# A change to a kernel

A Trainium2 kernel in raw Bass. Each change is traced through the code before it is run; then its result is given, and at the end why.

## The inputs

From the reference program:

~~~python
kernel_name = 'mk_gnn_preln_d1_gnn_r32_0dda8d'
_drawn_inputs = setup_inputs
def setup_inputs(seed: int=0):
    np.random.seed(seed)
    _w = jnp.asarray
    def _rec_inputs():
        import jax
        import jax.numpy as jnp
        _gk = jax.random.key(seed)
        x = -0.0001006 + 1 * jax.random.normal(jax.random.fold_in(_gk, 1), (3125, 96), jnp.float32)
        _s = jax.random.randint(jax.random.fold_in(_gk, 2), (50000,), 0, 3125, jnp.int32)
        _d = jax.random.randint(jax.random.fold_in(_gk, 3), (50000,), 0, 3125, jnp.int32)
        _loop = jnp.arange(3125, dtype=jnp.int32)
        src = jnp.concatenate([_s, _d, _loop])
        dst = jnp.concatenate([_d, _s, _loop])
        _o = jnp.argsort(dst, stable=True)
        src = src[_o]
        dst = dst[_o]
        edge_attr_17 = jax.random.uniform(jax.random.fold_in(_gk, 11), (103125, 17), jnp.float32, 0.0, 1)
        return (x, src, dst, edge_attr_17)
    x, src, dst, edge_attr_17 = _rec_inputs()
    def _L0_gnn_setup():
        import jax, jax.numpy as jnp
        import numpy as np
        N = 50000
        E = 25000
        D = 96
        ED = 17
        key = jax.random.key(seed)
        ks = jax.random.split(key, 12)
        x = jax.random.normal(ks[0], (N, D), dtype=jnp.float32)
        edge_index = jax.random.randint(ks[1], (2, E), 0, N, dtype=jnp.int64)
        edge_attr = jax.random.uniform(ks[2], (E, ED), dtype=jnp.float32)
        s = 1.0 / np.sqrt(ED)
        W1 = jax.random.uniform(ks[3], (D, ED), jnp.float32, -s, s)
        b1 = jax.random.uniform(ks[4], (D,), jnp.float32, -s, s)
        s = 1.0 / np.sqrt(D)
        W2 = jax.random.uniform(ks[5], (D, D), jnp.float32, -s, s)
        b2 = jax.random.uniform(ks[6], (D,), jnp.float32, -s, s)
        Ws = jax.random.uniform(ks[7], (D, D), jnp.float32, -s, s)
        bs = jax.random.uniform(ks[8], (D,), jnp.float32, -s, s)
        Wn = jax.random.uniform(ks[9], (D, D), jnp.float32, -s, s)
        bn = jax.random.uniform(ks[10], (D,), jnp.float32, -s, s)
        return {'x': x, 'edge_index': edge_index, 'edge_attr': edge_attr, 'W1': W1, 'b1': b1, 'W2': W2, 'b2': b2, 'Ws': Ws, 'bs': bs, 'Wn': Wn, 'bn': bn}
    _L0_gnn_all = _L0_gnn_setup()
    _L0_gnn_in = {k: v for k, v in _L0_gnn_all.items() if k in ('W1', 'b1', 'W2', 'b2', 'Ws', 'bs', 'Wn', 'bn')}
    del _L0_gnn_all
    return {'x': x, 'src': src, 'dst': dst, 'edge_attr_17': edge_attr_17, 'L0_gnn_W1': _L0_gnn_in['W1'], 'L0_gnn_b1': _L0_gnn_in['b1'], 'L0_gnn_W2': _L0_gnn_in['W2'], 'L0_gnn_b2': _L0_gnn_in['b2'], 'L0_gnn_Ws': _L0_gnn_in['Ws'], 'L0_gnn_bs': _L0_gnn_in['bs'], 'L0_gnn_Wn': _L0_gnn_in['Wn'], 'L0_gnn_bn': _L0_gnn_in['bn']}
def setup_inputs(seed=0):
    import zlib
    import numpy as np
    out = dict(_drawn_inputs(seed))
    spreads = {}
    factors = {}
    for name, (base, spread) in spreads.items():
        noise = np.random.default_rng([zlib.crc32(name.encode()), seed]).standard_normal(out[name].shape)
        drawn = base * np.exp(spread * noise) if base else spread * noise
        out[name] = jnp.asarray(drawn.astype(out[name].dtype))
    for name, factor in factors.items():
        out[name] = (out[name] * factor).astype(out[name].dtype)
    return out
~~~

## The kernel

This version passes the check below.

~~~python
import concourse.bass as bass
from concourse import mybir
from contextlib import ExitStack
N, D, ED, E = 3125, 96, 17, 103125
P = 128
TILE = P
BLOCK = 4
HALF = 4
HTILES = BLOCK * HALF
UNIT = 2 * HALF
TILES = -(-E // TILE)
BLOCKS = -(-TILES // BLOCK)
UNITS = BLOCKS // UNIT
REST = BLOCKS - UNITS * UNIT
HALVES = -(-BLOCKS // HALF)
TPAD = HALVES * HTILES
PADS = TPAD * TILE - E
BPAD = HALVES * HALF
PEG = (2, 2)
UPEG = sum(PEG)
PMAX = max(PEG)
WIN = 32
SWEEP = 512
SWEEPS = -(-N // SWEEP)
AGGW = SWEEPS * SWEEP
NP = 125
NC = N // NP
NQ = NC // 5
CHUNKS = [(0, 9), (9, 17), (17, NC)]
NPARTS = 3
A_PART = [0, 0, 0, 1, 1, 1, 2]
W_PART = [0, 1, 2, 0, 1, 2, 0]
KA = len(A_PART) * ED
KS = KA + NPARTS
assert AGGW >= N + WIN and KS <= P and 0 < REST <= HALF and TILES - UNITS * UNIT * BLOCK <= HTILES - PMAX
PICKS = PMAX * TILE
PICKS_LATE = 3
def peg_before(u, k):
    return UPEG * u + (0 if k else -PEG[0])
def peg_slices(k):
    work = [(j, c) for j in range(PEG[k]) for c in range(NC)]
    return [work[q * len(work) // HALF:(q + 1) * len(work) // HALF] for q in range(HALF)]
def peg_ends(k, q):
    return [j for j, c in peg_slices(k)[q] if c == NC - 1]
def peg_bank(k, j):
    return (j + k * PEG[0]) % 2
def peg_reuse(k, j):
    order = [peg_bank(a, b) for a in range(2) for b in range(PEG[a])] * 2
    at = UPEG + j + k * PEG[0]
    return next(d for d in range(1, at) if order[at - d] == order[at])
def gnn_layer(nc, x, src, src_rows, dst, attr, attr_rows, w1, w1_part, b1, w2, ws, wn, out):
    fp32, bf16, fp16, i32 = (mybir.dt.float32, mybir.dt.bfloat16, mybir.dt.float16, mybir.dt.int32)
    ALU = mybir.AluOpType
    ACT = mybir.ActivationFunctionType
    AX = mybir.AxisListType
    x_v = x.rearrange("(p c) f -> p c f", p=NP)
    out_v = out.rearrange("(p c) f -> p c f", p=NP)
    h_dram = nc.dram_tensor("h_rows", [N, D], fp32, kind="Internal").ap()
    h_v = h_dram.rearrange("(p c) f -> p c f", p=NP)
    with ExitStack() as ctx:
        def sb(name, shape, dt=fp32):
            return ctx.enter_context(nc.sbuf_tensor(name, shape, dt))
        def sem(name):
            return ctx.enter_context(nc.semaphore(name))
        def bank(name, dt=fp32):
            return ctx.enter_context(nc.psum_tensor(name, [P, 2048 // mybir.dt.size(dt)], dt))
        w1_sb = sb("w1_sb", [KS, D])
        w1_pick = sb("w1_pick", [KS, NPARTS])
        w1_hi = sb("w1_hi", [KS, D], bf16)
        w1_mid = sb("w1_mid", [KS, D], bf16)
        w1_r = sb("w1_r", [KS, D])
        w1_s = sb("w1_s", [KS, D], bf16)
        b1_sb = sb("b1_sb", [D, 1])
        w2_sb = sb("w2_sb", [D + 1, D])
        ws_sb = sb("ws_sb", [D + 2, D])
        wn_sb = sb("wn_sb", [D, D])
        x_sb = sb("x_sb", [NP, NC, D])
        h_sb = sb("h_sb", [NP, NC, D])
        tmp_n = sb("tmp_n", [NP, NC, D])
        stats = sb("stats", [NP, NC, 6])
        stat = sb("stat", [NP, 6, NC])
        h_part = sb("h_part", [NP, NPARTS, NC, D], bf16)
        hT = sb("hT", [D + 2, NC, NP])
        aggT = sb("aggT", [D, AGGW])
        dst_sb = sb("dst_sb", [P, TPAD], i32)
        dstf = sb("dstf", [P, TPAD])
        local = sb("local", [P, TPAD])
        off = sb("off", [P, TPAD])
        base_b = sb("base_b", [P, BPAD])
        base_i = sb("base_i", [1, BPAD], i32)
        outside = sb("outside", [P, 2])
        misfits = sb("misfits", [1, 1], i32)
        iota_i = sb("iota_i", [P, SWEEP], i32)
        iota_f = sb("iota_f", [P, SWEEP])
        diff = sb("diff", [P, P], i32)
        first_i = sb("first_i", [P, 1], i32)
        first = sb("first", [P, 1])
        ident = sb("ident", [P, P])
        ident_b = sb("ident_b", [P, P], bf16)
        ones = sb("ones", [P, P])
        eps = sb("eps", [P, 1])
        idx_sb = [sb(f"idx{k}", [P, HTILES], i32) for k in range(2)]
        srcb = [sb(f"srcb{k}", [NP, PICKS], i32) for k in range(2)]
        srcx = [sb(f"srcx{k}", [NP, PICKS], fp16) for k in range(2)]
        pick = [sb(f"pick{k}", [NP, NC, PICKS], bf16) for k in range(2)]
        nat = [sb(f"nat{k}", [P, HTILES, ED]) for k in range(2)]
        nat_r = sb("nat_r", [P, HTILES, ED])
        stack = [sb(f"stack{k}", [P, HTILES, KS], bf16) for k in range(2)]
        g_sb = [sb(f"gathered{k}", [P, HTILES, D]) for k in range(2)]
        stackT = [sb(f"stackT{k}", [KS, BLOCK * TILE], bf16) for k in range(2)]
        r_sb = [sb(f"relu{k}", [D + 1, BLOCK * TILE]) for k in range(2)]
        msg = [sb(f"msg{k}", [P, BLOCK, D]) for k in range(2)]
        hot = [sb(f"hot{k}", [P, BLOCK, WIN]) for k in range(2)]
        idx_one = sb("idx_one", [P, 1], i32)
        dst_one = sb("dst_one", [P, 1])
        nat_one = sb("nat_one", [P, ED])
        natT_one = sb("natT_one", [ED, TILE])
        hot_sweep = sb("hot_sweep", [P, SWEEP])
        ps_t = bank("ps_t", bf16)
        ps_l1 = [bank(f"ps_l1{k}") for k in range(2)]
        ps_l2 = [bank(f"ps_l2{k}") for k in range(2)]
        ps_ag = bank("ps_ag")
        ps_g = [bank(f"ps_g{k}") for k in range(2)]
        x_in = [sem(f"x_in{q}") for q in range(len(CHUNKS))]
        w_in, dst_in, h_out, stored = (sem(n) for n in ("w_in", "dst_in", "h_out", "stored"))
        v_step, a_step = sem("v_step"), sem("a_step")
        ones_set, iota_set, agg_zero, const_rows, idents = (
            sem(n) for n in ("ones_set", "iota_set", "agg_zero", "const_rows", "idents"))
        var_done, std_done, h_ready, hhi_done, hr_done, hmid_done, h_parts = (
            sem(n) for n in ("var_done", "std_done", "h_ready", "hhi_done", "hr_done", "hmid_done", "h_parts"))
        whi_done, wr_done, wmid_done, w1_ready = (sem(n) for n in ("whi_done", "wr_done", "wmid_done", "w1_ready"))
        base_read, own_rows = sem("base_read"), sem("own_rows")
        dstf_ready, base_ps, outside_ready, count_ps, flag_ready = (
            sem(n) for n in ("dstf_ready", "base_ps", "outside_ready", "count_ps", "flag_ready"))
        node_ps, node_sb = sem("node_ps"), sem("node_sb")
        idx_in = [sem(f"idx_in{k}") for k in range(2)]
        srcb_in = [sem(f"srcb_in{k}") for k in range(2)]
        nat_in = [sem(f"nat_in{k}") for k in range(2)]
        srcx_done, pick_done, ahi_done, ar_done, amid_done, stack_done = (
            sem(n) for n in ("srcx_done", "pick_done", "ahi_done", "ar_done", "amid_done", "stack_done"))
        gathered = [sem(f"gathered_in{s}") for s in range(UNIT)]
        t_done, copy_done, l1_done, relu_done, l2_done, msg_done = (
            sem(n) for n in ("t_done", "copy_done", "l1_done", "relu_done", "l2_done", "msg_done"))
        hot_done, scat_done, agg_done = (sem(n) for n in ("hot_done", "scat_done", "agg_done"))
        peg_done, evac_done = sem("peg_done"), sem("evac_done")
        out_ps, out_ready = sem("out_ps"), sem("out_ready")
        m_nat, m_idx, m_gather, m_t, m_copy, m_l1, m_relu, m_l2, m_msg, m_hot, m_scat, m_agg, m_dst, m_mask = (
            sem("m_" + n) for n in ("nat", "idx", "gather", "t", "copy", "l1", "relu", "l2", "msg", "hot", "scat",
                                    "agg", "dst", "mask"))
        block = ctx.enter_context(nc.Block())
        def known(i):
            return isinstance(i, int)
        def wait_count(eng, s, count):
            if not (known(count) and count < 1):
                eng.wait_ge(s, count)
        def landed(u, s):
            if known(u) and u < 0:
                return 0
            k, q = s // HALF, s % HALF
            each = max(0, min(BLOCK, HTILES - PEG[k] - q * BLOCK))
            first = BLOCK if k == 0 else each
            if known(u) and u == UNITS:
                each_last = max(0, min(BLOCK, TILES - (UNITS * UNIT + s) * BLOCK))
                return 16 * (first + each * (UNITS - 1) + each_last)
            return 16 * first + 16 * each * u
        def flag_on(eng):
            eng.wait_ge(flag_ready, 1)
            return eng.value_load(misfits[0:1, 0:1], min_val=0, max_val=TPAD * TILE)
        NODE_TASKS = -(-NC // 4)
        assert NODE_TASKS <= 2 * HALF
        ps_out = [ps_g[0], ps_g[1], ps_l1[0], ps_l1[1], ps_l2[0]]
        assert len(ps_out) == NQ
        @block.sync
        def _(sp):
            for q, (c0, c1) in enumerate(CHUNKS):
                sp.dma_start(x_sb[0:112, c0:c1], x_v[0:112, c0:c1]).then_inc(x_in[q], 16)
                sp.dma_start(x_sb[112:NP, c0:c1], x_v[112:NP, c0:c1]).then_inc(x_in[q], 16)
            def load_half(u, k):
                h = 2 * u + k
                wait_count(sp, ar_done, h - 1)
                sp.dma_start(nat[k][:, :, :], attr[h]).then_inc(nat_in[k], 16)
                wait_count(sp, srcx_done, h - 1)
                if not (known(u) and h == 0):
                    sp.dma_start(srcb[k][:, :], src_rows[bass.ds(h * HTILES + HTILES - PMAX, PMAX), :].rearrange("t e -> (t e)")
                             .unsqueeze(0).broadcast_to([NP, PICKS])).then_inc(srcb_in[k], 16)
                for q in range(HALF):
                    wait_count(sp, gathered[HALF * k + q], landed(u - 1, HALF * k + q))
                    sp.nop(nofuse=True)
                sp.dma_start(idx_sb[k][:, :], src[h]).then_inc(idx_in[k], 16)
            load_half(0, 0)
            load_half(0, 1)
            for q, (c0, c1) in enumerate(CHUNKS):
                sp.wait_ge(h_ready, q + 1)
                sp.dma_start(h_v[0:112, c0:c1], h_sb[0:112, c0:c1]).then_inc(h_out, 16)
                sp.dma_start(h_v[112:NP, c0:c1], h_sb[112:NP, c0:c1]).then_inc(h_out, 16)
            with sp.Fori(1, UNITS) as u:
                load_half(u, 0)
                load_half(u, 1)
            load_half(UNITS, 0)
            with sp.If(flag_on(sp) > 0):
                def load_tile(t):
                    wait_count(sp, m_gather, 16 * t)
                    sp.dma_start(idx_one[:, :], src_rows[bass.ds(t, 1), :].rearrange("t p -> p t")
                                 ).then_inc(m_idx, 16)
                    wait_count(sp, m_t, t)
                    sp.dma_start(nat_one[:, :], attr_rows[bass.ds(t * TILE, TILE), :]).then_inc(m_nat, 16)
                load_tile(0)
                with sp.Fori(1, TILES) as t:
                    load_tile(t)
            for q in range(NQ):
                sp.wait_ge(out_ready, q + 1)
                sp.dma_start(out_v[:, 5 * q:5 * q + 5], h_sb[:, 5 * q:5 * q + 5]).then_inc(stored, 16)
            sp.wait_ge(stored, 16 * NQ)
        @block.gpsimd
        def _(pool):
            pool.memset(ones[:, :], 1.0).then_inc(ones_set, 1)
            pool.iota(diff[:, :], [[1, P]], base=0, channel_multiplier=-1).then_inc(iota_set, 1)
            pool.iota(first_i[:, :], [[1, 1]], base=0, channel_multiplier=NC).then_inc(iota_set, 1)
            pool.iota(iota_i[:, :], [[1, SWEEP]], base=0, channel_multiplier=0).then_inc(iota_set, 1)
            pool.memset(aggT[:, :], 0.0).then_inc(agg_zero, 1)
            def gather(u, k, tiles):
                pool.wait_ge(idx_in[k], 16 * u + 16)
                wait_count(pool, msg_done, HALF * (2 * u + k - 1))
                pool.nop(nofuse=True)
                for j in range(tiles):
                    pool.indirect_dma_start(
                        g_sb[k][:, j, :], None, h_dram[:, :],
                        bass.IndirectOffsetOnAxis(ap=idx_sb[k][:, j:j + 1], axis=0)
                    ).then_inc(gathered[HALF * k + j // BLOCK], 16)
            pool.wait_ge(h_out, 32 * len(CHUNKS))
            gather(0, 0, HTILES)
            gather(0, 1, HTILES - PEG[1])
            with pool.Fori(1, UNITS) as u:
                gather(u, 0, HTILES - PEG[0])
                gather(u, 1, HTILES - PEG[1])
            gather(UNITS, 0, TILES - UNITS * UNIT * BLOCK)
            with pool.If(flag_on(pool) > 0):
                pool.wait_ge(msg_done, BLOCKS)
                def gather_tile(t):
                    wait_count(pool, m_msg, t)
                    pool.wait_ge(m_idx, 16 * t + 16)
                    pool.nop(nofuse=True)
                    pool.indirect_dma_start(
                        g_sb[0][:, 0, :], None, h_dram[:, :],
                        bass.IndirectOffsetOnAxis(ap=idx_one[:, :], axis=0)).then_inc(m_gather, 16)
                gather_tile(0)
                with pool.Fori(1, TILES) as t:
                    gather_tile(t)
        @block.scalar
        def _(act):
            a = nc.scalar
            act.dma_start(dst_sb[:, :], dst).then_inc(dst_in, 16)
            for t, w in ((w1_sb, w1), (w1_pick, w1_part), (b1_sb, b1), (w2_sb, w2), (ws_sb, ws), (wn_sb, wn)):
                act.dma_start(t[:, :], w).then_inc(w_in, 16)
            act.wait_ge(w_in, 96)
            a.copy(w1_hi[:, :], w1_sb[:, :]).then_inc(whi_done, 1)
            act.wait_ge(var_done, 1)
            a.activation(stat[:, 5, :], stat[:, 4, :], ACT.Sqrt, bias=eps[0:NP, 0:1],
                         scale=1.0 / D).then_inc(std_done, 1)
            act.wait_ge(wr_done, 1)
            a.copy(w1_mid[:, :], w1_r[:, :]).then_inc(wmid_done, 1)
            def attr_hi(u, k):
                act.wait_ge(nat_in[k], 16 * u + 16)
                wait_count(act, t_done, HALF * (2 * u + k - 1))
                a.copy(stack[k][:, :, 0:3 * ED].rearrange("p t (n f) -> p t n f", n=3),
                       nat[k][:, :, :].unsqueeze(2).broadcast_to([P, HTILES, 3, ED])).then_inc(ahi_done, 1)
            def attr_mid(u, k):
                act.wait_ge(ar_done, 2 * u + k + 1)
                a.copy(stack[k][:, :, 3 * ED:6 * ED].rearrange("p t (n f) -> p t n f", n=3),
                       nat_r[:, :, :].unsqueeze(2).broadcast_to([P, HTILES, 3, ED])).then_inc(amid_done, 1)
            def copy_stack(u, s):
                b = UNIT * u + s
                act.wait_ge(t_done, b + 1)
                wait_count(act, l1_done, b - 1)
                a.copy(stackT[s % 2][:, :], ps_t[0:KS, 0:BLOCK * TILE]).then_inc(copy_done, 1)
            def relu(u, s):
                b = UNIT * u + s
                act.wait_ge(l1_done, b + 1)
                wait_count(act, l2_done, b - 1)
                a.activation(r_sb[s % 2][0:D, :], ps_l1[s % 2][0:D, :], ACT.Relu).then_inc(relu_done, 1)
            def evacuate(u, k, j):
                act.wait_ge(peg_done, peg_before(u, k) + j + 1)
                wait_count(act, msg_done, HALF * (2 * u + k - 1))
                a.copy(g_sb[k][:, HTILES - PEG[k] + j, :], ps_g[peg_bank(k, j)][:, 0:D]).then_inc(evac_done, 1)
            def node_evacuate(i):
                act.wait_ge(node_ps, i + 1)
                n = min(4, NC - 4 * i)
                a.copy(hT[0:D, 4 * i:4 * i + n, :],
                       ps_g[i % 2][0:D, 0:n * NP].rearrange("p (c n) -> p c n", c=n)).then_inc(node_sb, 1)
            def turn(u, s, last=False):
                k, q = s // HALF, s % HALF
                eu, ek, eq = (u, k, q - 1) if q else (u, 0, HALF - 1) if k else (u - 1, 1, HALF - 1)
                if not (known(eu) and (eu < 0 or 2 * eu + ek == 0)) and not (last and q):
                    for j in peg_ends(ek, eq):
                        evacuate(eu, ek, j)
                if not last or s + 1 < REST:
                    copy_stack(*((u, s + 1) if s + 1 < UNIT else (u + 1, 0)))
                early = known(u) and u == 0 and s < HALF
                if early:
                    node_evacuate(2 * s)
                relu(u, s)
                if q == 0 and not last:
                    attr_hi(*((u + 1, 0) if k else (u, 1)))
                if q == 1 and not last:
                    attr_mid(*((u + 1, 0) if k else (u, 1)))
                if early and 2 * s + 1 < NODE_TASKS:
                    node_evacuate(2 * s + 1)
            attr_hi(0, 0)
            attr_mid(0, 0)
            copy_stack(0, 0)
            for s in range(UNIT):
                if s == 1:
                    a.copy(h_part[:, 0], h_sb[:, :, :]).then_inc(hhi_done, 1)
                if s == 3:
                    act.wait_ge(hr_done, 1)
                    a.copy(h_part[:, 1], tmp_n[:, :, :]).then_inc(hmid_done, 1)
                turn(0, s)
            with act.Fori(1, UNITS) as u:
                for s in range(UNIT):
                    turn(u, s)
            for s in range(REST):
                turn(UNITS, s, last=True)
            with act.If(flag_on(act) > 0):
                def tile_step(t):
                    act.wait_ge(m_t, t + 1)
                    wait_count(act, m_l1, t)
                    a.copy(natT_one[:, :], ps_l1[1][0:ED, 0:TILE]).then_inc(m_copy, 1)
                    act.wait_ge(m_l1, t + 1)
                    wait_count(act, m_l2, t)
                    a.activation(r_sb[0][0:D, 0:TILE], ps_l1[0][0:D, 0:TILE], ACT.Relu,
                                 bias=b1_sb[:, 0:1]).then_inc(m_relu, 1)
                tile_step(0)
                with act.Fori(1, TILES) as t:
                    tile_step(t)
        @block.tensor
        def _(pe):
            mm = nc.tensor.matmul
            pe.wait_ge(ones_set, 1)
            pe.wait_ge(dstf_ready, 1)
            mm(ps_l2[0][:, 0:BPAD], ones[0:1, :], dstf[0:1, 0:TPAD:BLOCK], start=True, stop=True).then_inc(base_ps, 1)
            pe.wait_ge(const_rows, 4)
            pe.wait_ge(idents, 2)
            pe.wait_ge(w_in, 96)
            pe.wait_ge(base_read, 1)
            pe.wait_ge(w1_ready, 1)
            def node_task(i):
                wait_count(pe, node_sb, i - 1)
                for c in range(min(4, NC - 4 * i)):
                    last = nc.tensor.transpose(ps_g[i % 2][0:D, c * NP:(c + 1) * NP], h_sb[:, 4 * i + c, :],
                                               ident[0:NP, 0:NP])
                last.then_inc(node_ps, 1)
            def own(q):
                for c in range(5):
                    mm(ps_out[q][0:NP, c * D:(c + 1) * D], hT[:, 5 * q + c, :], ws_sb[:, :],
                       start=(c == 0), stop=False)
            def transpose(u, s):
                b = UNIT * u + s
                if s % HALF == 0:
                    pe.wait_ge(stack_done, 2 * u + s // HALF + 1)
                wait_count(pe, copy_done, b)
                for j in range(BLOCK):
                    last = nc.tensor.transpose(ps_t[0:KS, j * TILE:(j + 1) * TILE],
                                               stack[s // HALF][:, (s % HALF) * BLOCK + j, :], ident_b[:, :])
                last.then_inc(t_done, 1)
            def layer1(u, s):
                b = UNIT * u + s
                pe.wait_ge(copy_done, b + 1)
                wait_count(pe, relu_done, b - 1)
                mm(ps_l1[s % 2][0:D, :], w1_s[:, :], stackT[s % 2][:, :], start=True, stop=True).then_inc(l1_done, 1)
            def layer2(u, s):
                b = UNIT * u + s
                pe.wait_ge(relu_done, b + 1)
                wait_count(pe, msg_done, b - 1)
                for j in range(BLOCK):
                    last = mm(ps_l2[s % 2][:, j * D:(j + 1) * D], r_sb[s % 2][:, j * TILE:(j + 1) * TILE],
                              w2_sb[:, :], start=True, stop=True)
                last.then_inc(l2_done, 1)
            def scatter(u, s):
                b = UNIT * u + s
                pe.wait_ge(msg_done, b + 1)
                pe.wait_ge(hot_done, b + 1)
                wait_count(pe, agg_done, b)
                for j in range(BLOCK):
                    last = mm(ps_ag[0:D, 0:WIN], msg[s % 2][:, j, :], hot[s % 2][:, j, :],
                              start=(j == 0), stop=(j == BLOCK - 1))
                last.then_inc(scat_done, 1)
            def gather(u, s):
                k, q = s // HALF, s % HALF
                if q == 0:
                    pe.wait_ge(pick_done, 2 * u + k + 1)
                for j, c in peg_slices(k)[q]:
                    ps = ps_g[peg_bank(k, j)]
                    if c == 0:
                        wait_count(pe, evac_done, peg_before(u, k) + j - peg_reuse(k, j) + 1)
                    at = PMAX - PEG[k] + j
                    for n in range(NPARTS):
                        last = mm(ps[:, 0:D], pick[k][:, c, at * TILE:(at + 1) * TILE], h_part[:, n, c, :],
                                  start=(c == 0 and n == 0), stop=(c == NC - 1 and n == NPARTS - 1))
                    if c == NC - 1:
                        last.then_inc(peg_done, 1)
            def turn(u, s, last=False):
                if not last or s + 1 < REST:
                    transpose(*((u, s + 1) if s + 1 < UNIT else (u + 1, 0)))
                early = known(u) and u == 0 and s < HALF
                if early:
                    node_task(2 * s)
                layer1(u, s)
                if not (known(u) and UNIT * u + s < 1):
                    layer2(*((u, s - 1) if s >= 1 else (u - 1, s + UNIT - 1)))
                if not (known(u) and UNIT * u + s < 2):
                    scatter(*((u, s - 2) if s >= 2 else (u - 1, s + UNIT - 2)))
                if early:
                    if 2 * s + 1 < NODE_TASKS:
                        node_task(2 * s + 1)
                elif not last:
                    gather(u, s)
            transpose(0, 0)
            for s in range(UNIT):
                if s == 0:
                    pe.wait_ge(h_ready, len(CHUNKS))
                if s == HALF:
                    pe.wait_ge(h_parts, 1)
                    pe.wait_ge(node_sb, NODE_TASKS)
                    pe.wait_ge(outside_ready, 1)
                    for k in range(2):
                        last = mm(ps_g[1][0:1, 0:1], outside[:, k:k + 1], ones[:, 0:1], start=(k == 0), stop=(k == 1))
                    last.then_inc(count_ps, 1)
                if s == HALF + 1:
                    pe.wait_ge(flag_ready, 1)
                turn(0, s)
            with pe.Fori(1, UNITS) as u:
                for s in range(UNIT):
                    turn(u, s)
            pe.wait_ge(own_rows, 1)
            for s in range(REST):
                turn(UNITS, s, last=True)
                if s == 0:
                    pe.wait_ge(evac_done, peg_before(UNITS, 0))
                    own(0)
                    own(1)
            layer2(UNITS, REST - 1)
            scatter(UNITS, REST - 2)
            pe.wait_ge(relu_done, BLOCKS)
            own(2)
            own(3)
            pe.wait_ge(msg_done, BLOCKS - 1)
            own(4)
            scatter(UNITS, REST - 1)
            with pe.If(flag_on(pe) > 0):
                pe.wait_ge(agg_done, BLOCKS)
                def tile_step(t):
                    pe.wait_ge(m_nat, 16 * t + 16)
                    wait_count(pe, m_copy, t)
                    nc.tensor.transpose(ps_l1[1][0:ED, 0:TILE], nat_one[:, :], ident[:, :]).then_inc(m_t, 1)
                    pe.wait_ge(m_copy, t + 1)
                    wait_count(pe, m_relu, t)
                    mm(ps_l1[0][0:D, 0:TILE], w1_sb[0:ED, :], natT_one[:, :], start=True, stop=True).then_inc(m_l1, 1)
                    pe.wait_ge(m_relu, t + 1)
                    wait_count(pe, m_msg, t)
                    mm(ps_l2[0][:, 0:D], r_sb[0][:, 0:TILE], w2_sb[:, :], start=True, stop=True).then_inc(m_l2, 1)
                    pe.wait_ge(m_msg, t + 1)
                    for w in range(SWEEPS):
                        pe.wait_ge(m_hot, SWEEPS * t + w + 1)
                        wait_count(pe, m_agg, SWEEPS * t + w)
                        mm(ps_ag[0:D, :], msg[0][:, 0, :], hot_sweep[:, :], start=True, stop=True).then_inc(m_scat, 1)
                tile_step(0)
                with pe.Fori(1, TILES) as t:
                    tile_step(t)
                pe.wait_ge(m_agg, SWEEPS * TILES)
                for q in range(2, NQ):
                    own(q)
            pe.wait_ge(agg_done, BLOCKS)
            for q in range(NQ):
                for c in range(5):
                    last = mm(ps_out[q][0:NP, c * D:(c + 1) * D], aggT[:, 5 * q + c:N:NC], wn_sb[:, :],
                              start=False, stop=(c == 4))
                last.then_inc(out_ps, 1)
        @block.vector
        def _(dve):
            v = nc.vector
            steps = [0]
            def step(ins):
                steps[0] += 1
                ins.then_inc(v_step, 1)
                dve.wait_ge(v_step, steps[0])
            v.memset(eps[:, :], 1e-5)
            for k in range(2):
                v.memset(r_sb[k][D:D + 1, :], 1.0).then_inc(const_rows, 1)
                v.memset(stack[k][:, :, KA:KS], 1.0).then_inc(const_rows, 1)
            for q, (c0, c1) in enumerate(CHUNKS):
                dve.wait_ge(x_in[q], 32)
                for c in range(c0, c1):
                    last = v.bn_stats(stats[:, c, :], x_sb[:, c, :])
            step(last)
            mean_e, mean_o = stats[:, :, 1], stats[:, :, 4]
            v.tensor_tensor(stat[:, 0, :], mean_e, mean_o, ALU.add)
            step(v.tensor_tensor(stat[:, 1, :], mean_e, mean_o, ALU.subtract))
            v.tensor_tensor(stat[:, 2, :], stats[:, :, 2], stats[:, :, 5], ALU.add)
            step(v.tensor_tensor(stat[:, 3, :], stat[:, 1, :], stat[:, 1, :], ALU.mult))
            v.scalar_tensor_tensor(stat[:, 4, :], stat[:, 3, :], D / 4.0, stat[:, 2, :], ALU.mult,
                                   ALU.add).then_inc(var_done, 1)
            v.tensor_scalar(stat[:, 1, :], stat[:, 0, :], 0.5, None, ALU.mult)
            dve.wait_ge(std_done, 1)
            step(v.reciprocal(stat[:, 3, :], stat[:, 5, :]))
            for c0, c1 in CHUNKS:
                for c in range(c0, c1):
                    last = v.tensor_scalar(tmp_n[:, c, :], x_sb[:, c, :], stat[:, 1, c:c + 1], stat[:, 3, c:c + 1],
                                           ALU.subtract, ALU.mult)
                step(last)
                v.tensor_scalar(h_sb[:, c0:c1, :], tmp_n[:, c0:c1, :], 0.0, None, ALU.max).then_inc(h_ready, 1)
            dve.wait_ge(iota_set, 3)
            v.tensor_scalar(ident[:, :], diff[:, :], 0.0, None, ALU.is_equal).then_inc(idents, 1)
            v.tensor_scalar(ident_b[:, :], diff[:, :], 0.0, None, ALU.is_equal).then_inc(idents, 1)
            v.tensor_copy(first[:, :], first_i[:, :]).then_inc(srcx_done, 1)
            v.tensor_copy(iota_f[:, :], iota_i[:, :]).then_inc(pick_done, 1)
            dve.wait_ge(dst_in, 16)
            v.tensor_copy(dstf[:, :], dst_sb[:, :]).then_inc(dstf_ready, 1)
            dve.wait_ge(base_ps, 1)
            v.tensor_scalar(base_b[:, :], ps_l2[0][:, 0:BPAD], 0.0, None, ALU.max).then_inc(base_read, 1)
            dve.wait_ge(base_read, 1)
            step(v.tensor_copy(base_i[:, :], base_b[0:1, :]))
            step(v.tensor_tensor(local[:, :].rearrange("p (g j) -> p g j", j=BLOCK),
                                 dstf[:, :].rearrange("p (g j) -> p g j", j=BLOCK),
                                 base_b[:, :].unsqueeze(2).broadcast_to([P, BPAD, BLOCK]), ALU.subtract))
            dve.wait_ge(whi_done, 1)
            v.tensor_tensor(w1_r[:, :], w1_sb[:, :], w1_hi[:, :], ALU.subtract).then_inc(wr_done, 1)
            def attr_r(u, k):
                h = 2 * u + k
                dve.wait_ge(ahi_done, h + 1)
                wait_count(dve, amid_done, h)
                v.tensor_tensor(nat_r[:, :, :], nat[k][:, :, :], stack[k][:, :, 0:ED],
                                ALU.subtract).then_inc(ar_done, 1)
            def attr_lo(u, k):
                h = 2 * u + k
                dve.wait_ge(amid_done, h + 1)
                v.tensor_tensor(stack[k][:, :, 6 * ED:7 * ED], nat_r[:, :, :], stack[k][:, :, 3 * ED:4 * ED],
                                ALU.subtract).then_inc(stack_done, 1)
            def src_offsets(u, k):
                h = 2 * u + k
                dve.wait_ge(srcb_in[k], 16 * (u + k))
                wait_count(dve, pick_done, h - 1)
                v.tensor_scalar(srcx[k][:, :], srcb[k][:, :], first[0:NP, 0:1], None,
                                ALU.subtract).then_inc(srcx_done, 1)
                dve.wait_ge(srcx_done, h + 1)
            def picks(u, k, q, part):
                h = 2 * u + k
                if q == 0 and part == 0:
                    wait_count(dve, peg_done, peg_before(u - 1, k) + PEG[k])
                cols = slice((PMAX - PEG[k]) * TILE, PICKS)
                c0, c1 = NC * q // HALF, NC * (q + 1) // HALF
                mid = c1 - PICKS_LATE
                for c in range(mid, c1) if part else range(c0, mid):
                    last = v.tensor_scalar(pick[k][:, c, cols], srcx[k][:, cols], float(c), None, ALU.is_equal)
                if q == HALF - 1 and part:
                    last.then_inc(pick_done, 1)
            def message(u, s):
                b, k, q = UNIT * u + s, s // HALF, s % HALF
                dve.wait_ge(l2_done, b + 1)
                dve.wait_ge(gathered[s], landed(u, s))
                if q == HALF - 1:
                    wait_count(dve, evac_done, peg_before(u, k) + PEG[k])
                wait_count(dve, scat_done, b - 1)
                v.tensor_tensor(msg[s % 2][:, :, :],
                                ps_l2[s % 2][:, 0:BLOCK * D].rearrange("p (j f) -> p j f", j=BLOCK),
                                g_sb[k][:, q * BLOCK:(q + 1) * BLOCK, :], ALU.mult).then_inc(msg_done, 1)
            def one_hot(u, s):
                b = UNIT * u + s
                wait_count(dve, scat_done, b - 1)
                v.tensor_tensor(hot[s % 2][:, :, :],
                                local[:, bass.ds(b * BLOCK, BLOCK)].unsqueeze(2).broadcast_to([P, BLOCK, WIN]),
                                iota_f[:, 0:WIN].unsqueeze(1).broadcast_to([P, BLOCK, WIN]),
                                ALU.is_equal).then_inc(hot_done, 1)
            def window(u, s):
                return dve.value_load(base_i[0:1, bass.ds(UNIT * u + s, 1)], min_val=0, max_val=N - 1)
            def aggregate(u, s, at):
                b = UNIT * u + s
                dve.wait_ge(scat_done, b + 1)
                wait_count(dve, agg_done, b)
                win = aggT[:, bass.ds(at, WIN)]
                v.tensor_tensor(win, win, ps_ag[0:D, 0:WIN], ALU.add).then_inc(agg_done, 1)
            def turn(u, s, last=False):
                q = s % HALF
                nu, nk = (u, 1) if s < HALF else (u + 1, 0)
                pu, ps = (u, s - 1) if s else (u - 1, UNIT - 1)
                qu, qs = (u, s - 2) if s >= 2 else (u - 1, s + UNIT - 2)
                adds = not (known(u) and UNIT * u + s < 2)
                before = not (known(u) and UNIT * u + s == 0)
                more = not last and not (known(u) and u == UNITS)
                if before:
                    message(pu, ps)
                if q == 0 and more:
                    src_offsets(nu, nk)
                if q == 1 and more:
                    attr_r(nu, nk)
                if q == 2 and more:
                    attr_lo(nu, nk)
                if before:
                    one_hot(pu, ps)
                if more:
                    picks(nu, nk, q, 0)
                if adds:
                    at = window(qu, qs)
                if more:
                    picks(nu, nk, q, 1)
                if adds:
                    aggregate(qu, qs, at)
            attr_r(0, 0)
            dve.wait_ge(wmid_done, 1)
            step(v.tensor_tensor(w1_r[:, :], w1_r[:, :], w1_mid[:, :], ALU.subtract))
            step(v.tensor_scalar(w1_r[:, :], w1_r[:, :], w1_pick[:, 2:3], None, ALU.mult))
            step(v.scalar_tensor_tensor(w1_r[:, :], w1_mid[:, :], w1_pick[:, 1:2], w1_r[:, :], ALU.mult, ALU.add))
            v.scalar_tensor_tensor(w1_s[:, :], w1_hi[:, :], w1_pick[:, 0:1], w1_r[:, :], ALU.mult,
                                   ALU.add).then_inc(w1_ready, 1)
            attr_lo(0, 0)
            dve.wait_ge(agg_zero, 1)
            for s in range(UNIT):
                if s == 1:
                    step(v.tensor_scalar(off[:, :], local[:, :], float(WIN), 0.0, ALU.is_ge, ALU.add,
                                         accum_out=outside[:, 0:1]))
                    v.tensor_scalar(off[:, :], local[:, :], 0.0, 0.0, ALU.is_lt, ALU.add,
                                    accum_out=outside[:, 1:2]).then_inc(outside_ready, 1)
                if s == 5:
                    dve.wait_ge(count_ps, 1)
                    v.tensor_scalar(misfits[:, :], ps_g[1][0:1, 0:1], float(-PADS), None,
                                    ALU.add).then_inc(flag_ready, 1)
                if s == 6:
                    v.memset(hT[D:D + 2, :, :], 1.0).then_inc(own_rows, 1)
                if s == 2:
                    dve.wait_ge(hhi_done, 1)
                    v.tensor_tensor(tmp_n[:, :, :], h_sb[:, :, :], h_part[:, 0], ALU.subtract).then_inc(hr_done, 1)
                if s == 4:
                    dve.wait_ge(hmid_done, 1)
                    v.tensor_tensor(h_part[:, 2], tmp_n[:, :, :], h_part[:, 1], ALU.subtract).then_inc(h_parts, 1)
                turn(0, s)
            with dve.Fori(1, UNITS) as u:
                for s in range(UNIT):
                    turn(u, s)
            for s in range(REST):
                turn(UNITS, s, last=True)
            message(UNITS, REST - 1)
            one_hot(UNITS, REST - 1)
            for b in range(BLOCKS - 2, BLOCKS):
                aggregate(b // UNIT, b % UNIT, window(b // UNIT, b % UNIT))
            with dve.If(flag_on(dve) > 0):
                dve.wait_ge(agg_done, BLOCKS)
                masks = [0]
                def mask(ins):
                    masks[0] += 1
                    ins.then_inc(m_mask, 1)
                    dve.wait_ge(m_mask, masks[0])
                mask(v.tensor_scalar(off[:, :], local[:, :], 0.0, None, ALU.is_ge))
                mask(v.scalar_tensor_tensor(off[:, :], local[:, :], float(WIN), off[:, :], ALU.is_lt, ALU.mult))
                mask(v.tensor_scalar(local[:, :], dstf[:, :], 1.0, None, ALU.add))
                mask(v.tensor_tensor(off[:, :], off[:, :], local[:, :], ALU.mult))
                mask(v.tensor_tensor(dstf[:, :], dstf[:, :], off[:, :], ALU.subtract))
                def tile_step(t):
                    v.tensor_copy(dst_one[:, :], dstf[:, bass.ds(t, 1)]).then_inc(m_dst, 1)
                    dve.wait_ge(m_l2, t + 1)
                    dve.wait_ge(m_gather, 16 * t + 16)
                    wait_count(dve, m_scat, SWEEPS * t)
                    v.tensor_tensor(msg[0][:, 0, :], ps_l2[0][:, 0:D], g_sb[0][:, 0, :],
                                    ALU.mult).then_inc(m_msg, 1)
                    dve.wait_ge(m_dst, t + 1)
                    for w in range(SWEEPS):
                        wait_count(dve, m_scat, SWEEPS * t + w)
                        v.tensor_scalar(hot_sweep[:, :], iota_f[:, :], dst_one[:, 0:1], float(-w * SWEEP),
                                        ALU.subtract, ALU.is_equal).then_inc(m_hot, 1)
                        dve.wait_ge(m_scat, SWEEPS * t + w + 1)
                        wait_count(dve, m_agg, SWEEPS * t + w)
                        win = aggT[:, w * SWEEP:(w + 1) * SWEEP]
                        v.tensor_tensor(win, win, ps_ag[0:D, :], ALU.add).then_inc(m_agg, 1)
                tile_step(0)
                with dve.Fori(1, TILES) as t:
                    tile_step(t)
            for q in range(NQ):
                dve.wait_ge(out_ps, q + 1)
                cs = slice(5 * q, 5 * q + 5)
                v.scalar_tensor_tensor(h_sb[:, cs, :], ps_out[q][0:NP, 0:5 * D].rearrange("p (c f) -> p c f", c=5),
                                       0.0, x_sb[:, cs, :], ALU.max, ALU.add).then_inc(out_ready, 1)
def kernel(x, src, dst, edge_attr_17, L0_gnn_W1, L0_gnn_b1, L0_gnn_W2, L0_gnn_b2, L0_gnn_Ws, L0_gnn_bs,
           L0_gnn_Wn, L0_gnn_bn):
    import numpy as np
    import concourse.bacc as bacc
    from concourse.bass_utils import run_bass_kernel_spmd
    def padded(a, fill):
        a = np.asarray(a)
        return np.concatenate([a, np.full((PADS, *a.shape[1:]), fill, a.dtype)])
    def by_half(a, fill):
        a = padded(a, fill)
        return np.ascontiguousarray(a.reshape(HALVES, HTILES, TILE, *a.shape[1:]).swapaxes(1, 2))
    src_h, dst_h = by_half(src, 0), by_half(dst, -1)
    b1, b2, bs, bn = (np.asarray(b)[None, :] for b in (L0_gnn_b1, L0_gnn_b2, L0_gnn_bs, L0_gnn_bn))
    w1_t = np.asarray(L0_gnn_W1).T
    parts = np.concatenate([np.repeat(W_PART, ED), np.arange(NPARTS)])
    arrays = {
        "x_in": np.ascontiguousarray(x),
        "src_half": src_h,
        "src_rows": padded(src, 0).reshape(TPAD, TILE),
        "dst_tiles": np.ascontiguousarray(dst_h.swapaxes(0, 1).reshape(TILE, TPAD)),
        "attr_half": by_half(edge_attr_17, 0),
        "attr_rows": padded(edge_attr_17, 0),
        "w1_rows": np.concatenate([w1_t] * len(W_PART) + [b1] * NPARTS),
        "w1_part": (parts[:, None] == np.arange(NPARTS)[None, :]).astype(np.float32),
        "b1_col": np.ascontiguousarray(b1.T),
        "w2_t": np.concatenate([np.asarray(L0_gnn_W2).T, b2]),
        "ws_t": np.concatenate([np.asarray(L0_gnn_Ws).T, bs, bn]),
        "wn_t": np.ascontiguousarray(np.asarray(L0_gnn_Wn).T),
    }
    nc = bacc.Bacc("TRN2", target_bir_lowering=False, num_devices=1)
    args = [nc.dram_tensor(n, a.shape, mybir.dt.from_np(a.dtype), kind="ExternalInput").ap()
            for n, a in arrays.items()]
    out = nc.dram_tensor("out_rows", [N, D], mybir.dt.float32, kind="ExternalOutput").ap()
    gnn_layer(nc, *args, out)
    r = run_bass_kernel_spmd(nc, [arrays], core_ids=[0])
    return r.results[0]["out_rows"]
~~~

## The check

Each version is built for the chip and then run in the instruction-level simulator with its race detector on. The run must end, and the outputs must be finite and agree with the reference within bounds. A version can fail by a data race, a semaphore race, a deadlock, NaN or inf, wrong values, a read of memory that it has not written, or a refusal by the build. The simulator fills memory that was never written with NaN and refuses most reads of bytes that still belong to an earlier tile.

## Change 1, to the kernel above

~~~diff
--- before.py
+++ after.py
@@ -27,6 +27,7 @@
 NC = N // NP
 NQ = NC // 5
 CHUNKS = [(0, 9), (9, 17), (17, NC)]
+POOL_COLS, ACT_COLS = 2, 2
 NPARTS = 3
 A_PART = [0, 0, 0, 1, 1, 1, 2]
 W_PART = [0, 1, 2, 0, 1, 2, 0]
@@ -98,7 +99,7 @@
         ident = sb("ident", [P, P])
         ident_b = sb("ident_b", [P, P], bf16)
         ones = sb("ones", [P, P])
-        eps = sb("eps", [P, 1])
+        eps = sb("eps", [P, 2])
         idx_sb = [sb(f"idx{k}", [P, HTILES], i32) for k in range(2)]
         srcb = [sb(f"srcb{k}", [NP, PICKS], i32) for k in range(2)]
         srcx = [sb(f"srcx{k}", [NP, PICKS], fp16) for k in range(2)]
@@ -123,13 +124,14 @@
         ps_g = [bank(f"ps_g{k}") for k in range(2)]
         x_in = [sem(f"x_in{q}") for q in range(len(CHUNKS))]
         w_in, dst_in, h_out, stored = (sem(n) for n in ("w_in", "dst_in", "h_out", "stored"))
-        v_step, a_step = sem("v_step"), sem("a_step")
+        v_step, p_step = sem("v_step"), sem("p_step")
         ones_set, iota_set, agg_zero, const_rows, idents = (
             sem(n) for n in ("ones_set", "iota_set", "agg_zero", "const_rows", "idents"))
-        var_done, std_done, h_ready, hhi_done, hr_done, hmid_done, h_parts = (
-            sem(n) for n in ("var_done", "std_done", "h_ready", "hhi_done", "hr_done", "hmid_done", "h_parts"))
+        var_done, std_done, scale_done, mean_done, shift_done, h_dve, hhi_done, hr_done, hmid_done, h_parts = (
+            sem(n) for n in ("var_done", "std_done", "scale_done", "mean_done", "shift_done", "h_dve", "hhi_done", "hr_done", "hmid_done", "h_parts"))
         whi_done, wr_done, wmid_done, w1_ready = (sem(n) for n in ("whi_done", "wr_done", "wmid_done", "w1_ready"))
-        base_read, own_rows = sem("base_read"), sem("own_rows")
+        h_act, h_pool = sem("h_act"), sem("h_pool")
+        base_read, own_rows, eps_set = sem("base_read"), sem("own_rows"), sem("eps_set")
         dstf_ready, base_ps, outside_ready, count_ps, flag_ready = (
             sem(n) for n in ("dstf_ready", "base_ps", "outside_ready", "count_ps", "flag_ready"))
         node_ps, node_sb = sem("node_ps"), sem("node_sb")
@@ -190,7 +192,8 @@
             load_half(0, 0)
             load_half(0, 1)
             for q, (c0, c1) in enumerate(CHUNKS):
-                sp.wait_ge(h_ready, q + 1)
+                for part in (h_dve, h_act, h_pool):
+                    sp.wait_ge(part, q + 1)
                 sp.dma_start(h_v[0:112, c0:c1], h_sb[0:112, c0:c1]).then_inc(h_out, 16)
                 sp.dma_start(h_v[112:NP, c0:c1], h_sb[112:NP, c0:c1]).then_inc(h_out, 16)
             with sp.Fori(1, UNITS) as u:
@@ -227,6 +230,16 @@
                         g_sb[k][:, j, :], None, h_dram[:, :],
                         bass.IndirectOffsetOnAxis(ap=idx_sb[k][:, j:j + 1], axis=0)
                     ).then_inc(gathered[HALF * k + j // BLOCK], 16)
+            pool.wait_ge(scale_done, 1)
+            for q, (c0, c1) in enumerate(CHUNKS):
+                p0 = c1 - POOL_COLS
+                for c in range(p0, c1):
+                    last = nc.gpsimd.tensor_scalar(tmp_n[:, c, :], x_sb[:, c, :], stat[:, 1, c:c + 1], stat[:, 3, c:c + 1],
+                                                   ALU.subtract, ALU.mult)
+                last.then_inc(p_step, 1)
+                pool.wait_ge(p_step, q + 1)
+                nc.gpsimd.tensor_scalar(h_sb[:, p0:c1, :], tmp_n[:, p0:c1, :], 0.0, None,
+                                        ALU.max).then_inc(h_pool, 1)
             pool.wait_ge(h_out, 32 * len(CHUNKS))
             gather(0, 0, HTILES)
             gather(0, 1, HTILES - PEG[1])
@@ -249,14 +262,23 @@
         @block.scalar
         def _(act):
             a = nc.scalar
+            act.wait_ge(eps_set, 1)
+            a.activation(eps[:, 1:2], eps[:, 0:1], ACT.Sqrt)
             act.dma_start(dst_sb[:, :], dst).then_inc(dst_in, 16)
             for t, w in ((w1_sb, w1), (w1_pick, w1_part), (b1_sb, b1), (w2_sb, w2), (ws_sb, ws), (wn_sb, wn)):
                 act.dma_start(t[:, :], w).then_inc(w_in, 16)
-            act.wait_ge(w_in, 96)
-            a.copy(w1_hi[:, :], w1_sb[:, :]).then_inc(whi_done, 1)
             act.wait_ge(var_done, 1)
             a.activation(stat[:, 5, :], stat[:, 4, :], ACT.Sqrt, bias=eps[0:NP, 0:1],
                          scale=1.0 / D).then_inc(std_done, 1)
+            act.wait_ge(shift_done, 1)
+            for c0, c1 in CHUNKS:
+                a1 = c1 - POOL_COLS
+                for c in range(a1 - ACT_COLS, a1):
+                    last = a.activation(h_sb[:, c, :], x_sb[:, c, :], ACT.Relu, bias=stat[:, 0, c:c + 1],
+                                        scale=stat[:, 3, c:c + 1])
+                last.then_inc(h_act, 1)
+            act.wait_ge(w_in, 96)
+            a.copy(w1_hi[:, :], w1_sb[:, :]).then_inc(whi_done, 1)
             act.wait_ge(wr_done, 1)
             a.copy(w1_mid[:, :], w1_r[:, :]).then_inc(wmid_done, 1)
             def attr_hi(u, k):
@@ -310,6 +332,8 @@
             copy_stack(0, 0)
             for s in range(UNIT):
                 if s == 1:
+                    act.wait_ge(h_dve, len(CHUNKS))
+                    act.wait_ge(h_pool, len(CHUNKS))
                     a.copy(h_part[:, 0], h_sb[:, :, :]).then_inc(hhi_done, 1)
                 if s == 3:
                     act.wait_ge(hr_done, 1)
@@ -417,7 +441,8 @@
             transpose(0, 0)
             for s in range(UNIT):
                 if s == 0:
-                    pe.wait_ge(h_ready, len(CHUNKS))
+                    for part in (h_dve, h_act, h_pool):
+                        pe.wait_ge(part, len(CHUNKS))
                 if s == HALF:
                     pe.wait_ge(h_parts, 1)
                     pe.wait_ge(node_sb, NODE_TASKS)
@@ -483,7 +508,7 @@
                 steps[0] += 1
                 ins.then_inc(v_step, 1)
                 dve.wait_ge(v_step, steps[0])
-            v.memset(eps[:, :], 1e-5)
+            v.memset(eps[:, 0:1], 1e-5).then_inc(eps_set, 1)
             for k in range(2):
                 v.memset(r_sb[k][D:D + 1, :], 1.0).then_inc(const_rows, 1)
                 v.memset(stack[k][:, :, KA:KS], 1.0).then_inc(const_rows, 1)
@@ -499,15 +524,20 @@
             step(v.tensor_tensor(stat[:, 3, :], stat[:, 1, :], stat[:, 1, :], ALU.mult))
             v.scalar_tensor_tensor(stat[:, 4, :], stat[:, 3, :], D / 4.0, stat[:, 2, :], ALU.mult,
                                    ALU.add).then_inc(var_done, 1)
-            v.tensor_scalar(stat[:, 1, :], stat[:, 0, :], 0.5, None, ALU.mult)
+            v.tensor_scalar(stat[:, 1, :], stat[:, 0, :], 0.5, None, ALU.mult).then_inc(mean_done, 1)
+            dve.wait_ge(mean_done, 1)
             dve.wait_ge(std_done, 1)
-            step(v.reciprocal(stat[:, 3, :], stat[:, 5, :]))
+            v.reciprocal(stat[:, 3, :], stat[:, 5, :]).then_inc(scale_done, 1)
+            dve.wait_ge(scale_done, 1)
+            v.scalar_tensor_tensor(stat[:, 0, :], stat[:, 1, :], -1.0, stat[:, 3, :], ALU.mult,
+                                   ALU.mult).then_inc(shift_done, 1)
             for c0, c1 in CHUNKS:
+                c1 -= POOL_COLS + ACT_COLS
                 for c in range(c0, c1):
                     last = v.tensor_scalar(tmp_n[:, c, :], x_sb[:, c, :], stat[:, 1, c:c + 1], stat[:, 3, c:c + 1],
                                            ALU.subtract, ALU.mult)
                 step(last)
-                v.tensor_scalar(h_sb[:, c0:c1, :], tmp_n[:, c0:c1, :], 0.0, None, ALU.max).then_inc(h_ready, 1)
+                v.tensor_scalar(h_sb[:, c0:c1, :], tmp_n[:, c0:c1, :], 0.0, None, ALU.max).then_inc(h_dve, 1)
             dve.wait_ge(iota_set, 3)
             v.tensor_scalar(ident[:, :], diff[:, :], 0.0, None, ALU.is_equal).then_inc(idents, 1)
             v.tensor_scalar(ident_b[:, :], diff[:, :], 0.0, None, ALU.is_equal).then_inc(idents, 1)
@@ -627,6 +657,8 @@
                     v.memset(hT[D:D + 2, :, :], 1.0).then_inc(own_rows, 1)
                 if s == 2:
                     dve.wait_ge(hhi_done, 1)
+                    dve.wait_ge(h_act, len(CHUNKS))
+                    dve.wait_ge(h_pool, len(CHUNKS))
                     v.tensor_tensor(tmp_n[:, :, :], h_sb[:, :, :], h_part[:, 0], ALU.subtract).then_inc(hr_done, 1)
                 if s == 4:
                     dve.wait_ge(hmid_done, 1)
~~~

### Trace

**Step 1, the diff.**
- H1 adds constants `POOL_COLS, ACT_COLS = 2, 2`.
- H2 widens `eps` to [P, 2].
- H3 drops `a_step` and `h_ready`. It adds `p_step`, `scale_done`, `mean_done`, `shift_done`, `h_dve`, `h_act`, `h_pool`, `eps_set`.
- H4: the sync engine waits on three semaphores per chunk.
- H5: GpSimd normalises the last two columns of each chunk (`tmp_n`, `h_sb`).
- H6: ScalarE does a dummy Sqrt into `eps[:, 1:2]`, then Relu on two columns per chunk. The `w1_hi` copy moves later.
- H7: ScalarE waits before its `h_part[:, 0]` copy.
- H8: TensorE waits on all three counts.
- H9, H10: VectorE's memset covers `eps[:, 0:1]`; its stat chain is re-signalled, `stat[:, 0, :]` becomes the shift, and its column ranges shrink.
- H11: VectorE gets extra waits before the `tmp_n` residual.

**Step 2, names and space.** The ten names in the `var_done ...` tuple match ten strings. No printed line still uses `h_ready` or `a_step`. Semaphores grow by six, from 81 to 87, below the 256 on the core, of which some are reserved. `eps` grows 4 bytes per partition.

**Step 3, column coverage.** Chunk (0, 9): VectorE 0..4, ScalarE 5 and 6, GpSimd 7 and 8. Chunk (9, 17): 9..12, 13 and 14, 15 and 16. Chunk (17, 25): 17..20, 21 and 22, 23 and 24. All 25 columns are written exactly once. `tmp_n` gets no value for the ScalarE columns in this phase, but its next use is a full overwrite at s == 2, so nothing reads those bytes unwritten.

**Step 4, eps.** Does the dummy Sqrt read unwritten bytes? `v.memset(eps[:, 0:1], 1e-5).then_inc(eps_set, 1)` covers 128 partitions, and ScalarE has `act.wait_ge(eps_set, 1)`. It writes column 1, which has no reader. The real Sqrt uses column 0 as bias. The memset is VectorE's first instruction and waits on nothing, so the ScalarE DMAs behind it do get issued.

**Step 5, stat rows on VectorE.** Row 1 is overwritten by the 0.5 scaling after the `step` on the square of row 1 has completed. `mean_done` reaches 1 and VectorE waits for it. Row 3 is overwritten by the reciprocal; its old reader is the row 4 instruction, which raises `var_done`. ScalarE waits on that before raising `std_done`, which VectorE awaits. The write is ordered.
The new row 0 write, -1 * row 1 * row 3, needs three things: row 0's old reader finished (`mean_done`), row 1 complete (`mean_done`), row 3 complete (`dve.wait_ge(scale_done, 1)`). All are met. The Trainium skill's VectorE page warns that the drain does not protect a same-engine read of a [P, 1] scalar. Here the subsequent scalar reads of rows 1 and 3 follow explicit waits, and row 0 is not read by VectorE again.

**Step 6, GpSimd.** `pool.wait_ge(scale_done, 1)` follows VectorE's waits on `mean_done` and on every `x_in[q] >= 32`, so rows 1, 3 and `x_sb` are all visible. The scalars are two fp32 [125, 1] pointers, the same dtype, and everything is in SBUF, so the PSUM ban does not bite.
Chunk 0: columns 7 and 8 are written, the second raises `p_step` to 1, then `wait_ge(p_step, 1)`, then max over both. Could column 7 be stale, since only column 8 signals? The GPSIMD page of the Trainium skill says each core serves its own 16 partitions and takes up the next instruction only after finishing its share, and that completion requires written data from all eight cores. Column 8's completion therefore follows each core's share of column 7. The middle trip waits for 2, the last for 3. Only this queue raises `p_step`, and each raise is awaited before the next.

**Step 7, ScalarE columns.** `act.wait_ge(shift_done, 1)` orders rows 0 and 3 and, transitively, `x_sb`. Relu(rstd * x - mean * rstd) equals the old max of (x - mean) * rstd apart from fp32 rounding. Bias and scale are [125, 1] pointers, which ACTIVATE accepts. The second Relu of each chunk carries `h_act`; ScalarE is a strict FIFO, so its completion also covers the first. `h_act` ends at 3.

**Step 8, moved w1 copy.** VectorE needs `whi_done` only after its normalisation and `local`. ScalarE's new position depends on `shift_done`, raised earlier on VectorE, and on DMAs already issued. Is there a cycle through `base_ps`? TensorE's first matmul needs only `ones_set`, raised before GpSimd's new wait, and `dstf_ready`, which needs `dst_in` and nothing from the moved copy. No cycle forms. VectorE's reads of `w1_sb` and `w1_pick` still follow `whi_done`, which follows `w_in >= 96`.

**Step 9, ScalarE reads its own h_sb columns.** At s == 1 the copy to `h_part[:, 0]` waits on `h_dve` and `h_pool` but not on `h_act`. Is this a same-engine read without a wait? At s == 0 TensorE executes `wait_ge(h_act, 3)` (the loop over parts) before `turn(0, 0)`. That turn issues `node_task(0)`, raising `node_ps`. ScalarE's own `turn(0, 0)` runs `node_evacuate(0)` with `act.wait_ge(node_ps, 1)`, before s == 1. Completion of the Relus is thus ordered through TensorE.

**Step 10, stores and gather.** The sync engine at chunk q waits for q + 1 on all three counts, each raised by one in-order engine. GpSimd finishes its three chunks before `pool.wait_ge(h_out, 96)`, so its new work feeds the stores rather than blocking behind them. `h_out` totals 3 * 32 = 96.

**Step 11, later overwrites.** At s == 2 VectorE overwrites all of `tmp_n`, which GpSimd wrote and read. `dve.wait_ge(h_pool, 3)` orders both, and `h_act >= 3` covers ScalarE's part of `h_sb`. The final `h_sb` write comes after those waits and after `gathered`, whose DMAs follow `h_out`. No access remains loose.

**Step 12, forecast.** The riskiest access is ScalarE's unguarded read of its own `h_sb` columns, closed by `act.wait_ge(node_ps, i + 1)` behind TensorE's `h_act` wait. The two-column GpSimd sequence comes next, closed by `pool.wait_ge(p_step, q + 1)`. No fault was found in order, coverage, legality or progress, so the version should pass.

Verdict before the run: it passes the check (chance of passing: 90 in 100).

### Result

The version passed the check.

## Why change 1 passed

A near version failed with a semaphore race:

~~~text
SemaphoreRace: SP (I-72) waits for semaphore $119 h_ready >= 3, which can be met by Activation (I-520) (incremented it to 1), Activation (I-522) (incremented it to 2), Activation (I-524) (incremented it to 3) and also by Activation (I-520) (incremented it to 1), DVE (I-1967) (incremented it to 4), Pool (I-235) (incremented it to 5): on hardware the wait may pass after either.
~~~

From that version to this one (the hunks that bear on the fault; 2 others are left out):

~~~diff
--- before.py
+++ after.py
@@ -128,7 +128,8 @@
         ones_set, iota_set, agg_zero, const_rows, idents = (
             sem(n) for n in ("ones_set", "iota_set", "agg_zero", "const_rows", "idents"))
-        var_done, std_done, scale_done, mean_done, shift_done, h_ready, hhi_done, hr_done, hmid_done, h_parts = (
-            sem(n) for n in ("var_done", "std_done", "scale_done", "mean_done", "shift_done", "h_ready", "hhi_done", "hr_done", "hmid_done", "h_parts"))
+        var_done, std_done, scale_done, mean_done, shift_done, h_dve, hhi_done, hr_done, hmid_done, h_parts = (
+            sem(n) for n in ("var_done", "std_done", "scale_done", "mean_done", "shift_done", "h_dve", "hhi_done", "hr_done", "hmid_done", "h_parts"))
         whi_done, wr_done, wmid_done, w1_ready = (sem(n) for n in ("whi_done", "wr_done", "wmid_done", "w1_ready"))
+        h_act, h_pool = sem("h_act"), sem("h_pool")
         base_read, own_rows, eps_set = sem("base_read"), sem("own_rows"), sem("eps_set")
         dstf_ready, base_ps, outside_ready, count_ps, flag_ready = (
@@ -192,5 +193,6 @@
             load_half(0, 1)
             for q, (c0, c1) in enumerate(CHUNKS):
-                sp.wait_ge(h_ready, 3 * q + 3)
+                for part in (h_dve, h_act, h_pool):
+                    sp.wait_ge(part, q + 1)
                 sp.dma_start(h_v[0:112, c0:c1], h_sb[0:112, c0:c1]).then_inc(h_out, 16)
                 sp.dma_start(h_v[112:NP, c0:c1], h_sb[112:NP, c0:c1]).then_inc(h_out, 16)
@@ -238,5 +240,5 @@
                 pool.wait_ge(p_step, q + 1)
                 nc.gpsimd.tensor_scalar(h_sb[:, p0:c1, :], tmp_n[:, p0:c1, :], 0.0, None,
-                                        ALU.max).then_inc(h_ready, 1)
+                                        ALU.max).then_inc(h_pool, 1)
             pool.wait_ge(h_out, 32 * len(CHUNKS))
             gather(0, 0, HTILES)
@@ -275,5 +277,5 @@
                     last = a.activation(h_sb[:, c, :], x_sb[:, c, :], ACT.Relu, bias=stat[:, 0, c:c + 1],
                                         scale=stat[:, 3, c:c + 1])
-                last.then_inc(h_ready, 1)
+                last.then_inc(h_act, 1)
             act.wait_ge(w_in, 96)
             a.copy(w1_hi[:, :], w1_sb[:, :]).then_inc(whi_done, 1)
@@ -438,5 +442,6 @@
             for s in range(UNIT):
                 if s == 0:
-                    pe.wait_ge(h_ready, 3 * len(CHUNKS))
+                    for part in (h_dve, h_act, h_pool):
+                        pe.wait_ge(part, len(CHUNKS))
                 if s == HALF:
                     pe.wait_ge(h_parts, 1)
@@ -533,5 +538,5 @@
                                            ALU.subtract, ALU.mult)
                 step(last)
-                v.tensor_scalar(h_sb[:, c0:c1, :], tmp_n[:, c0:c1, :], 0.0, None, ALU.max).then_inc(h_ready, 1)
+                v.tensor_scalar(h_sb[:, c0:c1, :], tmp_n[:, c0:c1, :], 0.0, None, ALU.max).then_inc(h_dve, 1)
             dve.wait_ge(iota_set, 3)
             v.tensor_scalar(ident[:, :], diff[:, :], 0.0, None, ALU.is_equal).then_inc(idents, 1)
~~~

The easiest break is the hand-off of `h_sb`. Each chunk is now finished by three engines that run independently, and the sync engine must not store it until all three parts exist.

The near version counted them on one semaphore, with `sp.wait_ge(h_ready, 3 * q + 3)`. The message says that the first such wait, `h_ready >= 3`, can be met by Activation I-520, I-522 and I-524 alone. These are three chunks of ScalarE columns, while DVE I-1967 and Pool I-235 may still be outstanding. A sum does not say who contributed, so chunk 0 could be stored with VectorE or GpSimd columns missing.

In this version the increments are `h_dve`, `h_act` and `h_pool`. Each is raised once per chunk by one engine in chunk order, and `for part in (h_dve, h_act, h_pool)` with `sp.wait_ge(part, q + 1)` demands each contribution. TensorE's loop over the same three names, at `len(CHUNKS)`, replaces the total of 9.

The rule behind the message is that each increment a wait did not count, but which could help to meet it in place of one it counted, must be ordered after the wait or after the increments it counted. The remaining GpSimd hazard, `tmp_n` written and then read, is closed by `pool.wait_ge(p_step, q + 1)`. ScalarE's own `h_sb` columns are ordered for its later copy through TensorE's `h_act` wait and `act.wait_ge(node_ps, i + 1)`.

The trace in hindsight. The forecast was right. Step 10 decides it: the sync engine waits for q + 1 on three counts, each raised by one engine. Step 9 closes the less visible read of ScalarE's own columns.

Recounted: the columns in step 3 add to 25 with no overlap; step 2's net of six semaphores is eight added less two removed; step 10's 96 is three chunks of two stores at 16.



The trace ranked ScalarE's read and the GpSimd pair as riskiest and did not name the shared-counter alternative, though step 10 gives the property that excludes it. The result settles the doubts about order and deadlock for the simulator; the two-instruction GpSimd sequence on a chip is not run.

To carry over. When work on one buffer is split over several engines, check that every wait names each engine's own count, or that every increment it does not count is ordered after the wait or after those it counts. Without that order, a wait on a shared total can be met by one engine running ahead by several chunks.
